# A change to a kernel

A Trainium2 kernel in raw Bass. Each change is traced through the code before it is run; then its result is given, and at the end why.

## The inputs

From the reference program:

~~~python
kernel_name = 'mk_flamingo_gated_d1_seqx_r8_3669c9'
~~~

The reference program's inputs, by name, type and shape:

~~~text
x: float32 [32, 128, 128]
ctx_1024: float32 [32, 120, 128]
mask_SxS2_ik0: int32 [128, 120]
g_xattn: float32 [1]
g_ffn: float32 [1]
L0_xattn_Wq: float32 [128, 128]
L0_xattn_bq: float32 [128]
L0_xattn_Wk: float32 [128, 128]
L0_xattn_bk: float32 [128]
L0_xattn_Wv: float32 [128, 128]
L0_xattn_bv: float32 [128]
L0_xattn_Wo: float32 [128, 128]
L0_xattn_bo: float32 [128]
L0_ffn_gate_w: float32 [128, 8]
L0_ffn_gate_b: float32 [8]
L0_ffn_w1: float32 [8, 128, 512]
L0_ffn_b1: float32 [8, 512]
L0_ffn_w2: float32 [8, 512, 128]
L0_ffn_b2: float32 [8, 128]
~~~

## The kernel

This version passes the check below. Parts that the changes do not touch are left out, as marked.

~~~python
from contextlib import ExitStack
import concourse.bass as bass
from concourse import mybir
F32 = mybir.dt.float32
F32R = mybir.dt.float32r
I32 = mybir.dt.int32
U32 = mybir.dt.uint32
ALU = mybir.AluOpType
ACT = mybir.ActivationFunctionType
AX_X = mybir.AxisListType.X
B, LQ, D = 32, 128, 128
LK = 120
NH, DK = 16, 8
NE, FF = 8, 512
NC = FF // 128
GB = 4
NG = B // GB
HG = 4
NHG = NH // HG
NP = GB * NHG
TOK = GB * LQ
KEYS = GB * LK
EPS = 1e-5
MASKED = -1e30
NR = GB * NG + 6
EXTRAS = {0: (("V", 0), ("C", 1)), 1: (("K", 1), ("PROJ", -1)),
          2: (("Z", 1), ("Q", 1)), 3: (("Z2", -1), ("GATE", -1))}
FIRST = ("C", "K", "Z", "Q", "V")
SB = (5, 1, 2)
NB = len(SB)
SB0 = [sum(SB[:b]) for b in range(NB)]
LAST = [SB0[b] + SB[b] for b in range(NB)]
TS = 256
TH = TS // 128
FULL = [(2 * n * TOK - NE * (TS - 1)) // TS for n in LAST[:-1]]
HS = 128
SINGLES = NE + 1
PAIRED = ((2 * NG * TOK + NE * (HS - 1)) // HS - SINGLES + 1) // 2
NTB = [n - b for n, b in zip(FULL + [PAIRED], [0] + FULL)] + [SINGLES]
UNIT = [TS] * NB + [HS]
NPH = len(NTB)
NTM = max(NTB)
CAP = NG * TOK
NJ = CAP // TS
ROWS = NE * CAP + NE * TS
W_B1 = FF + NC * D
W_B2 = W_B1 + NC
WROW = W_B2 + D
NW = 6
NZ = 6
ROUTE_1, ROUTE = 4, 17
R_COUNT = 10
R_POS = 13
NTAB = 13
ZW, Z_TOK, Z_EXP = D + 4, D, D + 1
NYO = 10
NDP = NYO + 6
TRASH = 2 + NDP * TS
UB = GB // 2
NU = B // UB
NYG = 6
NPT = 8
ZROW = 8 * ZW
NIT = 48
LEAD = TH + 1
OPENING = ((-2, (0, 1)), (-1, (2,)))
CA = NC // TH
PAIRS = 4
DRAIN_PAIRS = {32: 4, 33: 3, 34: 3, 35: 2, 36: 2, 37: 2}
NEVER = 10 ** 6
def tile_order():
    pairs = NTB[NB - 1]
    run = -(-pairs // ((SINGLES + 1) // 2))
    order, single = [(b, i) for b in range(NB - 1) for i in range(NTB[b])], 0
    for i in range(pairs):
        order.append((NB - 1, i))
        if i % run == run - 1:
            two = range(single, min(single + 2, SINGLES))
            order += [(NB, c) for c in two]
            single += len(two)
    return order + [(NB, c) for c in range(single, SINGLES)]
TILES = tile_order()
NT = len(TILES)
def halves(n):
    return UNIT[TILES[n][0]] // HS
HALF = [(n, r) for n in range(NT) for r in range(halves(n))]
NH2 = len(HALF)
HALF0 = [HALF.index((n, 0)) for n in range(NT)] + [NH2]
SUBS = 2 * (NH2 + TH)
def round_plan():
    subs, k, j = {}, B, 0
    while j < SUBS and k < NR:
        n = 2 * DRAIN_PAIRS.get(k, PAIRS)
        subs[k] = list(range(j, min(j + n, SUBS)))
        j, k = j + n, k + 1
    return subs
PLAN = round_plan()
OPEN = B - 1
ROUND_OF = {j: k for k, js in PLAN.items() for j in js}
PLANNED = len(ROUND_OF)
FIRST_SUB = min(PLAN, default=B)
LAST_U = min(NHG * (FIRST_SUB - 1) + 1, NHG * B - 1)
STEPS = [o[0] for o in OPENING] + list(range(SUBS // 2))
STEP = {i: m for m, i in enumerate(STEPS)}
def rows_in(i):
    if i < 0:
        return dict(OPENING)[i]
    return (i + LEAD,) if i + LEAD < NH2 else ()
def rows_out(i):
    return i - TH if i >= TH else None
def chunks(i):
    n, r = HALF[i]
    each = NC // halves(n)
    return range(r * each, (r + 1) * each)
ZT_THROUGH = [sum(1 for i in STEPS[:m + 1] if rows_in(i)) for m in range(len(STEPS))]
YO_THROUGH = [sum(1 for i in STEPS[:m + 1] if rows_out(i) is not None) for m in range(len(STEPS))]
H_THROUGH = [sum(len(chunks(i)) for i in range(a + 1)) for a in range(NH2)]
STEP_OF_ROWS = {q: m for m, i in enumerate(STEPS) for q in rows_in(i)}
def late_u(a):
    return a % 2 == 0
def in_u(n):
    return n % 2 == 1 and n <= LAST_U
def prior_t(n):
    return max([m for m in range(max(n - 3, 0), n) if in_u(m) == in_u(n)], default=-1)
def sb_of(F):
    return max(b for b in range(NB) if SB0[b] <= F)
def entries_of(k):
    G, p = divmod(k, GB)
    found = []
    for one in EXTRAS[p]:
        F = G + one[1] if one else -1
# ... lines 132 to 138 left out
def riding(F):
    return ("RANK", F) not in ENTRY
def entry_order():
    order = [(name, 0) for name in FIRST]
    for k in range(NR):
        order += [key for key in entries_of(k) if key]
    return {key: n for n, key in enumerate(order)}
ENTRY = entry_order()
def rank_with(k):
    G, p = divmod(k + 1, GB)
    return G - 2 if p == 1 and 0 <= G - 2 < NG and riding(G - 2) else None
def at(group, per_group, k):
    return group * per_group + k
def wait(eng, sem, value):
    if value > 0:
        eng.wait_ge(sem, value)
def build(nc, x, ctx, mask, g_x, g_f, wq, bq, wk, bk, wv, bv, wo, bo, gate_w, gate_b, w1, b1, w2, b2,
          ident, sel, iota, hmask, out):
    with ExitStack() as es:
        def sb(name, shape, dt=F32):
            return es.enter_context(nc.sbuf_tensor(name, shape, dt))
        def ps(name):
            return es.enter_context(nc.psum_tensor(name, [128, 512], F32))
        def sem(name):
            return es.enter_context(nc.semaphore(name))
        zs = nc.dram_tensor("zs", [ROWS, ZW], F32, kind="Internal").ap()
        res = nc.dram_tensor("res", [TRASH + 2 * B * LQ, D], F32, kind="Internal").ap()
        wpk = nc.dram_tensor("wpk", [NE, 128, WROW], F32, kind="Internal").ap()
        b2d = nc.dram_tensor("b2d", [NE, D], F32, kind="Internal").ap()
        X = sb("X", [128, B, D])
        ctx_sb = sb("ctx_sb", [LK, B, D])
        I = sb("I", [128, 128])
# ... lines 171 to 185 left out
        hm = sb("hm", [128, HG])
# ... lines 187 to 209 left out
        eps4 = sb("eps4", [128, GB])
        mhalf4 = sb("mhalf4", [128, GB])
        stat1 = sb("stat1", [128, GB, 6])
        mv1 = sb("mv1", [128, NG, GB, 2])
        rstd1 = sb("rstd1", [128, NG, 2, GB])
# ... lines 215 to 217 left out
        z1 = sb("z1", [128, GB, D])
# ... lines 219 to 221 left out
        Q = sb("Q", [128, 2, TOK])
        Kb = sb("Kb", [128, 2, HG, KEYS])
        Kt = sb("Kt", [128, KEYS])
        Vm = sb("Vm", [LK, 2, GB * HG, NHG * (32 + DK)])
        oneV = sb("oneV", [LK, NHG, 32])
        nmax = sb("nmax", [128, 4, HG])
        P = sb("P", [128, 4, HG, LK])
        PT = sb("PT", [LK, NPT, HG * LQ])
        orec = sb("orec", [128, LQ])
        OT = sb("OT", [128, 2, TOK])
# ... lines 232 to 245 left out
        CU = sb("CU", [128, B + 1, NE], F32R)
# ... lines 247 to 266 left out
        tab = sb("tab", [128, NPH, 2, NTM], I32)
        wbuf = sb("wbuf", [128, NW, WROW])
        zin = sb("zin", [128, NZ, TH, ZW])
        zT = sb("zT", [128, 2, TS])
        H = sb("H", [128, 2, NC, TS])
        yo = sb("yo", [128, NYO, TH, D])
        dpos = sb("dpos", [128, NDP, TH], U32)
        dsum = sb("dsum", [128, NDP, TH])
        own_i = sb("own_i", [128, NDP * TH], I32)
        own = sb("own", [128, NDP, TH])
        yg = sb("yg", [128, NYG, UB, 2, D])
        spare = sb("spare", [128, 1])
        Sb = [ps(f"S{g}") for g in range(NHG)]
        Tb = ps("T")
        Eb = ps("E")
        Ob = ps("O")
        Ub = ps("U")
        in_begin = sem("in_begin")
        in_id = sem("in_id")
        in_first = sem("in_first")
        in_mask = sem("in_mask")
        in_wv = sem("in_wv")
        in_const = sem("in_const")
        in_x = [sem(f"in_x{r}") for r in range(2)]
        in_ctx = [sem(f"in_ctx{r}") for r in range(3)]
# ... lines 292 to 299 left out
        const_done = sem("const_done")
        bvo_ready = sem("bvo_ready")
        e_ready = sem("e_ready")
        e_free = sem("e_free")
        s_ready = sem("s_ready")
        s_free = sem("s_free")
        ln1_step = sem("ln1_step")
        rstd1_done = sem("rstd1_done")
        z1_done = sem("z1_done")
        max_done = sem("max_done")
        t_ready = sem("t_ready")
        pt_act = sem("pt_act")
        pt_dve = sem("pt_dve")
        pv_done = sem("pv_done")
        kb_done = sem("kb_done")
        kb_first = sem("kb_first")
        o_free = sem("o_free")
        orec_done = sem("orec_done")
        xb_done = sem("xb_done")
        ln2_step = sem("ln2_step")
        rstd2_done = sem("rstd2_done")
        z2_done = sem("z2_done")
        b2p_ready = sem("b2p_ready")
        route_step = sem("route_step")
        rank_read = sem("rank_read")
        ediff_done = sem("ediff_done")
        pw_step = sem("pw_step")
        table_step = sem("table_step")
        tot_read = sem("tot_read")
# ... lines 329 to 344 left out
        N_FIRST = 16 * 5
        N_CONST = 16 * 9
        N_WPK = 16 * (NE + 3)
        X_PARTS = ((GB, 2 * GB), (2 * GB, B))
        C_PARTS = ((0, GB), (GB, 2 * GB), (2 * GB, B))
        def group_x(G):
            return X[:, G * GB:(G + 1) * GB, :]
        def batch_x(G, i):
            return X[:, G * GB + i, :]
        def bank(*key):
            return Sb[ENTRY[key]] if ENTRY[key] < NHG else Eb
        def ranked(eng, F):
            if riding(F):
                eng.wait_ge(rank_read, sum(1 for f in range(F + 1) if riding(f)))
            else:
                freed(eng, "RANK", F)
        def ready(eng, *key):
            eng.wait_ge(e_ready, ENTRY[key] + 1)
        def freed(eng, *key):
            eng.wait_ge(e_free, ENTRY[key] + 1)
        def copied(eng, n):
            if n >= 0 and n % NHG >= 2:
                eng.wait_ge(pt_act, 2 * (n // NHG) + n % NHG - 1)
            elif n >= 0:
                eng.wait_ge(pt_dve, 2 * (n // NHG) + n % NHG + 1)
        def t_bank(n):
            return Ub if in_u(n) else Tb
        def u_bank(a):
            return Tb if late_u(a) else Ub
        def y_bank(m):
            return Sb[m % 2]
        def sent(r, n):
            return 16 * sum(halves(m) for m in range(r, n, NYO))
        def stored(eng):
            for r in range(NYO):
                wait(eng, y_out[r], sent(r, NT))
        def table_ready(eng, ph):
            eng.wait_ge(table_step, NTAB * (ph + 1))
        def zt_part(q):
            return zT[:, q // 2 % 2, q % 2 * HS:q % 2 * HS + HS]
        def h_part(q):
            return slice(q % 2 * HS, q % 2 * HS + HS)
        def unit_x(u):
            return X[:, u * UB:(u + 1) * UB, :]
# ... lines 389 to 421 left out
            def load_w(n):
                ph, i = TILES[n]
                wait(sp, yo_done, HALF0[max(n - NW + 1, 0)])
                if i == 0:
                    table_ready(sp, ph)
                e = sp.value_load(tab[0:1, ph, 1, i:i + 1], min_val=0, max_val=NE - 1)
                sp.dma_start(wbuf[:, n % NW, :], wpk[bass.ds(e, 1)].squeeze(0)).then_inc(w_in[n % NW], 16)
            def load_z(n):
                ph, i = TILES[n]
                if i == 0:
                    table_ready(sp, ph)
                    for q in range(2):
                        sp.wait_ge(scat[q], 16 * 2 * GB * ((LAST[min(ph, NB - 1)] + 1 - q) // 2))
                if n >= NZ:
                    sp.wait_ge(zt_done, ZT_THROUGH[STEP_OF_ROWS[HALF0[n - NZ + 1] - 1]])
                row = sp.value_load(tab[0:1, ph, 0, i:i + 1], min_val=0, max_val=ROWS - UNIT[ph])
                sp.dma_start(zin[:, n % NZ, 0:halves(n), :], zs[bass.ds(row, UNIT[ph])].rearrange("(h p) d -> p h d", p=128)
                             ).then_inc(z_in[n % NZ], 16)
            def load_results(u):
                if u >= NYG:
                    sp.wait_ge(comb_done, u - NYG + 1)
                sp.dma_start(yg[:, u % NYG, :, :, :].rearrange("p i k d -> p (i k) d"),
                             res[TRASH:].rearrange("(p c) d -> p c d", p=LQ)[:, 2 * UB * u:2 * UB * (u + 1), :]
                             ).then_inc(yg_in[u % NYG], 16)
            def result(u):
                sp.wait_ge(comb_done, u + 1)
                sp.dma_start(out[u * UB:(u + 1) * UB].rearrange("b q d -> q b d"), unit_x(u)).then_inc(out_done, 16)
# ... lines 449 to 468 left out
        def _(pe):
            mm = nc.tensor.matmul
            def entry(*key):
                if ENTRY[key] >= len(FIRST):
                    pe.wait_ge(e_free, ENTRY[key])
                return bank(*key)
            def z_entry(G):
                a = entry("Z", G)
                pe.wait_ge(z1_done, G + 1)
                for i in range(GB):
                    last = nc.tensor.transpose(a[:, i * LQ:(i + 1) * LQ], z1[:, i, :], I[:])
                last.then_inc(e_ready, 1)
            def c_entry(G):
                a = entry("C", G)
                pe.wait_ge(in_ctx[min(G, 2)], 16)
                for i in range(GB):
                    last = nc.tensor.transpose(a[:, i * LK:(i + 1) * LK], ctx_sb[:, G * GB + i, :], I[0:LK, 0:LK])
                last.then_inc(e_ready, 1)
            def k_entry(G):
                a = entry("K", G)
                freed(pe, "C", G)
                mm(a[:, 0:KEYS], wk_sb[:].rearrange("p g r -> p (g r)"), cT[:], start=True, stop=True).then_inc(e_ready, 1)
            def q_entry(G):
                a = entry("Q", G)
                freed(pe, "Z", G)
                mm(a[:], wq_sb[:].rearrange("p g r -> p (g r)"), z1T[:], start=True, stop=True).then_inc(e_ready, 1)
            def v_entry(G):
                a = entry("V", G)
                freed(pe, "C", G)
                for i in range(GB):
                    last = mm(a[0:LK, i * D:(i + 1) * D], cT[:, i * LK:(i + 1) * LK], wv_sb[:], start=True, stop=True)
                last.then_inc(e_ready, 1)
            def add_mask(n):
                if n < NHG:
                    freed(pe, FIRST[n], 0)
                else:
                    pe.wait_ge(s_free, n - NHG + 1)
                mm(Sb[n % NHG][:, 0:HG * LK].rearrange("p (j k) -> p j k", j=HG), I_r[:],
                   mb_r[:].unsqueeze(1).broadcast_to((128, HG, LK)), start=True, stop=False)
            def scores(k):
                G, i = divmod(k, GB)
                if i == 0:
                    freed(pe, "Q", G)
                    pe.wait_ge(kb_done, G + 1)
                    pe.wait_ge(kb_first, 1)
                for g in range(NHG):
                    r = slice(32 * g, 32 * g + 32)
                    mm(Sb[g][:, 0:HG * LK].rearrange("p (j k) -> p j k", j=HG), Q[r, G % 2, i * LQ:(i + 1) * LQ],
                       Kb[r, G % 2, :, i * LK:(i + 1) * LK], start=False, stop=True,
                       tile_position=(32 * g, 0)).then_inc(s_ready, 1)
            def transposes(n):
                pe.wait_ge(s_free, n + 1)
                copied(pe, prior_t(n))
                for j in range(HG):
                    last = nc.tensor.transpose(t_bank(n)[0:LK, j * LQ:(j + 1) * LQ], P[:, n % 4, j, :], I[:])
                last.then_inc(t_ready, 1)
# ... lines 525 to 536 left out
            def sums(k):
                for g in range(NHG):
                    for j in range(HG):
                        last = mm(Ob[32 * j:32 * j + 32, LQ:2 * LQ], oneV[:, g, :],
                                  PT[:, (NHG * k + g) % NPT, j * LQ:(j + 1) * LQ],
                                  start=(g == 0), stop=(g == NHG - 1), tile_position=(0, 32 * j))
                F = rank_with(k)
                if F is not None:
                    last = ranks(F, Ob[:, 2 * LQ:512])
                last.then_inc(pv_done, 1)
            def proj_entry(G):
                a = entry("PROJ", G)
                pe.wait_ge(o_free, at(G, GB, GB) + 1)
                for i in range(GB):
                    last = mm(a[:, i * D:(i + 1) * D], OT[:, G % 2, i * LQ:(i + 1) * LQ], wo_sb[:], start=True, stop=True)
                last.then_inc(e_ready, 1)
            def z2_entry(F):
                a = entry("Z2", F)
                pe.wait_ge(z2_done, F + 1)
                for i in range(GB):
                    last = nc.tensor.transpose(a[:, i * LQ:(i + 1) * LQ], z2[:, F % 2, i, 0:D], I[:])
                last.then_inc(e_ready, 1)
            def gate_entry(F):
                a = entry("GATE", F)
                freed(pe, "Z2", F)
                for i in range(GB):
                    last = mm(a[:, i * NE:(i + 1) * NE], z2T[:, i * LQ:(i + 1) * LQ], wg_sb[:], start=True, stop=True)
                last.then_inc(e_ready, 1)
            def ranks(F, a):
                c0 = F * GB
                pe.wait_ge(route_step, at(F, ROUTE, R_COUNT))
                mm(a[:, 0:GB * NE], tri[:], Mh[:].rearrange("p i e -> p (i e)"), start=True, stop=False)
                last = mm(a[:, 0:GB * NE], ones[:], CU[:, c0:c0 + GB, :].rearrange("p i e -> p (i e)"), start=False,
                          stop=True)
                if F + 1 in LAST:
                    last = mm(a[:, GB * NE:(GB + 1) * NE], ones[:], CU[:, c0 + GB, :], start=True, stop=True)
                return last
            def rank_entry(F):
                a = entry("RANK", F)
                ranks(F, a).then_inc(e_ready, 1)
# ... lines 577 to 594 left out
            def y_step(i):
                m = STEP[i]
                y = y_bank(m)
                if m >= 2:
                    wait(pe, yo_done, YO_THROUGH[m - 2])
                    wait(pe, zt_done, ZT_THROUGH[m - 2])
                else:
                    pe.wait_ge(s_free, NHG * (B - 1) + m + 1)
                q = rows_out(i)
                if q is not None:
                    n = HALF[q][0]
                    pe.wait_ge(h_done, H_THROUGH[HALF0[n + 1] - 1])
                    for c in range(NC):
                        last = mm(y[:, 2 * 128:3 * 128], H[:, q // 2 % 2, c, h_part(q)],
                                  wbuf[:, n % NW, FF + c * D:FF + (c + 1) * D], start=(c == 0), stop=(c == NC - 1))
                for q in rows_in(i):
                    n, h = HALF[q]
                    c0 = 3 if i != OPENING[0][0] else 2 + q % 2
                    pe.wait_ge(z_in[n % NZ], 16 * (n // NZ + 1))
                    last = nc.tensor.transpose(y[:, c0 * 128:(c0 + 1) * 128], zin[:, n % NZ, h, 0:D], I[:])
                last.then_inc(y_ready, 1)
            def pair(keys):
                for j in keys:
                    i, q = divmod(j, 2)
                    if q == 1:
                        y_step(i)
                    elif i < NH2:
                        first_product(i)
            def round_(k):
                ks = PLAN.get(k, [])
                old, new = 0 <= k - 1 < B, k + 1 < B
                first, second = entries_of(k)
                if first:
                    entries[first[0]](first[1])
                if old:
                    values(k - 1)
                    sums(k - 1)
                for g in range(NHG):
                    pair(ks[2 * g:2 * g + 2])
                    if new:
                        add_mask(NHG * (k + 1) + g)
                    if k < B:
                        transposes(NHG * k + g)
                    if g == 1 and second:
                        entries[second[0]](second[1])
                if k == 0:
                    pe.wait_ge(prep_dve, 16)
                    pe.wait_ge(b2t_done, 1)
                    mm(Ob[:, 0:D], bvb[:], wo_sb[:], start=True, stop=True).then_inc(bvo_ready, 1)
                if new:
                    scores(k + 1)
                if k == OPEN:
                    for i, _ in OPENING:
                        y_step(i)
            pe.wait_ge(in_id, 16)
            c_entry(0)
            pe.wait_ge(in_first, N_FIRST)
            k_entry(0)
            z_entry(0)
            pe.wait_ge(prep_dve, 5)
            add_mask(0)
            add_mask(1)
            q_entry(0)
            add_mask(2)
            add_mask(3)
            scores(0)
            pe.wait_ge(in_wv, 16)
            v_entry(0)
            pe.wait_ge(in_const, N_CONST)
            nc.tensor.transpose(Ob[0:NE, D:2 * D], b2_sb[:], I[:]).then_inc(b2p_ready, 1)
            for k in range(NR):
# ... lines 666 to 668 left out
        def _(act):
            def exps(n):
                act.wait_ge(max_done, n + 1)
                wait(act, t_ready, n - 3)
                a = Sb[n % NHG]
                for j in range(HG):
                    ins = nc.scalar.activation(P[:, n % 4, j, :], a[:, j * LK:(j + 1) * LK], ACT.Exp,
                                               bias=nmax[:, n % 4, j:j + 1])
                ins.then_inc(s_free, 1)
            def copy_pt(n):
                act.wait_ge(t_ready, n + 1)
                wait(act, pv_done, n // NHG - 1)
                nc.scalar.copy(PT[:, n % NPT, :], t_bank(n)[0:LK, :]).then_inc(pt_act, 1)
            def evict(name, G):
                key = (name, G)
                a = bank(*key)
                if name == "Z":
                    ready(act, *key)
                    nc.scalar.copy(z1T[:], a[:]).then_inc(e_free, 1)
                elif name == "V":
                    ready(act, *key)
                    if G == 0:
                        act.wait_ge(const_done, 3)
                    nc.scalar.copy(Vm[:, G % 2, :, :].rearrange("p b (g c) -> p (b g) c", g=NHG)[:, :, 0:DK],
                                   a[0:LK, :].rearrange("p (h d) -> p h d", d=DK)).then_inc(e_free, 1)
                elif name == "C":
                    ready(act, *key)
                    nc.scalar.copy(cT[:], a[:, 0:KEYS]).then_inc(e_free, 1)
                elif name == "K":
                    ready(act, *key)
                    wait(act, kb_done, G)
                    nc.scalar.activation(Kt[:], a[:, 0:KEYS], ACT.Identity, bias=bkn[:, 0:1]).then_inc(e_free, 1)
                elif name == "Z2":
                    ready(act, *key)
                    nc.scalar.copy(z2T[:], a[:]).then_inc(e_free, 1)
                elif name == "Q":
                    ready(act, *key)
                    nc.scalar.activation(Q[:, G % 2, :], a[:], ACT.Identity, bias=bqn[:, 0:1]).then_inc(e_free, 1)
            def hidden(a):
                n = HALF[a][0]
                act.wait_ge(u_ready, a + 1)
                q = (HALF0[n + 1] - 1 if halves(n) == TH else a) - 2 * TH
                if q >= 0:
                    act.wait_ge(y_ready, STEP[q + TH] + 1)
                w = halves(n) * HS
                for c, h in enumerate(chunks(a)):
                    half = H[:, a // 2 % 2, h, :] if halves(n) == TH else H[:, a // 2 % 2, h, h_part(a)]
                    nc.scalar.activation(half, u_bank(a)[:, c * w:(c + 1) * w], ACT.Relu,
                                         bias=wbuf[:, n % NW, W_B1 + h:W_B1 + h + 1]).then_inc(h_done, 1)
            def pair(keys):
                for j in keys:
                    if j % 2 == 0 and j // 2 < NH2:
                        hidden(j // 2)
            def round_(k):
                ks = PLAN.get(k, [])
                G, p = divmod(k, GB)
                first, second = entries_of(k)
                if k < B:
                    exps(NHG * k)
                pair(ks[0:1])
                if k < B:
                    exps(NHG * k + 1)
                if first:
                    evict(*first)
                if k == 0:
                    evict("V", 0)
                    act.wait_ge(in_const, N_CONST)
                    nc.scalar.activation(tx[:], gx[:], ACT.Tanh).then_inc(tanh_done, 1)
                    nc.scalar.activation(tf[:], gf[:], ACT.Tanh).then_inc(tanh_done, 1)
                    act.wait_ge(b2p_ready, 1)
                    nc.scalar.copy(b2t[:], Ob[0:NE, D:2 * D]).then_inc(b2t_done, 1)
                if k < B:
                    exps(NHG * k + 2)
                pair(ks[2:3])
                if k < B:
                    exps(NHG * k + 3)
                if second:
                    evict(*second)
                pair(ks[4:5])
                if k < B:
                    copy_pt(NHG * k + 2)
                    copy_pt(NHG * k + 3)
                pair(ks[6:7])
                if p == 0 and 0 <= G - 2 < NG:
                    act.wait_ge(route_step, at(G - 2, ROUTE, ROUTE_1))
                    nc.scalar.activation(ediff[:], diff[:], ACT.Exp).then_inc(ediff_done, 1)
            evict("C", 0)
            act.wait_ge(prep_dve, 3)
            evict("K", 0)
            evict("Z", 0)
            evict("Q", 0)
            for k in range(NR):
                round_(k)
            pair(range(PLANNED, SUBS))
            for u in range(NU):
                act.wait_ge(yg_in[u % NYG], 16 * (u // NYG + 1))
                for i in range(u * UB, (u + 1) * UB):
                    G, r = divmod(i, GB)
                    second = yg[:, u % NYG, i % UB, 1, :]
                    ins = nc.scalar.activation(second, second, ACT.Copy, scale=pw[:, G, 1, r:r + 1])
                ins.then_inc(weighed, 1)
        @block.gpsimd
        def _(pool):
            def rstd(mv, r, done, G):
                nc.gpsimd.tensor_tensor(r[:, 0, :], mv[:, :, 1], eps4[:], ALU.add).then_inc(done, 1)
                pool.wait_ge(done, at(G, 2, 1))
                nc.gpsimd.tensor_tensor(r[:, 1, :], r[:, 0, :], mhalf4[:], ALU.pow).then_inc(done, 1)
            def normalise(dst, G, mv, r, done, r_done, batches=range(GB)):
                pool.wait_ge(r_done, at(G, 2, 2))
                for i in batches:
                    ins = nc.gpsimd.tensor_scalar(dst[:, i, :], batch_x(G, i), mv[:, i, 0:1], r[:, 1, i:i + 1],
                                                  ALU.subtract, ALU.mult)
                if batches[-1] == GB - 1:
                    ins.then_inc(done, 1)
            def masked_keys(G, heads):
                if heads[0] == 0:
                    freed(pool, "K", G)
                    if G >= 2:
                        pool.wait_ge(s_ready, NP * (G - 1))
                for j in heads:
                    ins = nc.gpsimd.tensor_scalar(Kb[:, G % 2, j, :], Kt[:], hm[:, j:j + 1], None, ALU.mult)
                if heads[-1] == HG - 1:
                    ins.then_inc(kb_done, 1)
            def residual_base(G):
                if G >= 1:
                    freed(pool, "PROJ", G - 1)
                nc.gpsimd.tensor_tensor(xb[:], group_x(G), bo_sb[:].unsqueeze(1).broadcast_to((128, GB, D)),
                                        ALU.add).then_inc(xb_done, 1)
            def behind_sums(k):
                if 1 <= k <= B:
                    pool.wait_ge(pv_done, k)
            def scatter(F, part, parts):
                if part == 0:
                    if F == 0:
                        pool.wait_ge(zs_clear, 16)
                    pool.wait_ge(z2_done, F + 1)
                    pool.wait_ge(route_step, at(F, ROUTE, R_POS))
                for i in range(GB):
                    for k in range(2):
# ... lines 808 to 812 left out
            def scatter_out(i):
                q = rows_out(i)
                if q is None:
                    return
                n, h = HALF[q]
                pool.wait_ge(yo_done, q + 1)
                nc.gpsimd.indirect_dma_start(
                    out=res, out_offset=bass.IndirectOffsetOnAxis(ap=dpos[:, n % NDP, h:h + 1], axis=0),
                    in_=yo[:, n % NYO, h, :], in_offset=None).then_inc(y_out[n % NYO], 16)
            def half(F, n):
                if 0 <= F < NG - 1:
                    scatter(F, n, 2 * GB)
            def queries(G, batches):
                if 2 <= G < NG:
                    normalise(z1, G, mv1[:, G], rstd1[:, G], z1_done, rstd1_done, batches)
            def keys(G, j):
                if G < NG:
                    masked_keys(G, (j,))
            def rows(F):
                if 0 <= F < NG:
                    pool.wait_ge(ln2_step, at(F, 2, 2))
                    rstd(mv2[:], rstd2[:], rstd2_done, F)
                    if F >= 2:
                        pool.wait_ge(scat[F % 2], 16 * 2 * GB * (F // 2))
                    normalise(z2[:, F % 2, :, 0:D], F, mv2[:], rstd2[:], z2_done, rstd2_done)
            def round_(k):
                G, p = divmod(k, GB)
                if p == 0 and k < B:
                    if G >= 1:
                        ready(pool, "Z", G)
                    queries(G + 1, (0, 1))
                    behind_sums(k)
                    half(G - 3, 2)
                    queries(G + 1, (2,))
                    half(G - 3, 3)
                    queries(G + 1, (3,))
                    half(G - 3, 4)
                elif p == 1 and k < B:
                    behind_sums(k)
                    half(G - 3, 5)
                    keys(G + 1, 0)
                    half(G - 3, 6)
                    keys(G + 1, 1)
                    half(G - 3, 7)
                elif p == 2 and k < B:
                    rows(G - 1)
                    keys(G + 1, 2)
                elif p == 3 and k < B:
                    keys(G + 1, 3)
                    behind_sums(k)
                    half(G - 2, 0)
                    residual_base(G)
                    half(G - 2, 1)
                    if G + 2 < NG:
                        pool.wait_ge(ln1_step, at(G + 2, 2, 2))
                        rstd(mv1[:, G + 2], rstd1[:, G + 2], rstd1_done, G + 2)
                else:
                    if k == B:
                        behind_sums(k)
                        for n in range(2, 2 * GB):
                            half(G - 3, n)
                    elif k == B + 1:
                        rows(G - 1)
                    elif k == B + 2:
                        for n in range(2 * GB):
                            half(G - 2, n)
                    elif k == B + 5:
                        for part in range(GB):
                            scatter(G - 2, part, GB)
                for j in PLAN.get(k - 1, []) + (PLAN[k] if k == NR - 1 else []):
                    if j % 2:
                        scatter_out(j // 2)
            nc.gpsimd.memset(eps4[:], EPS)
            nc.gpsimd.memset(mhalf4[:], -0.5)
            nc.gpsimd.iota(it_i[:], pattern=[[1, NIT]], base=0, channel_multiplier=0).then_inc(prep_pool, 1)
            nc.gpsimd.iota(tri_i[:], pattern=[[1, 128]], base=0, channel_multiplier=-1).then_inc(prep_pool, 1)
            nc.gpsimd.iota(tok_i[:], pattern=[[2, B]], base=TRASH, channel_multiplier=2 * B)
            nc.gpsimd.iota(own_i[:], pattern=[[128, NDP * TH]], base=2, channel_multiplier=1).then_inc(prep_pool, 1)
            nc.gpsimd.memset(zero[:], 0.0).then_inc(prep_pool, 1)
            nc.gpsimd.memset(CU[:, 0, :].bitcast(F32), 0.0)
            nc.gpsimd.memset(z2[:, :, :, D:ZW], 0.0)
            nc.gpsimd.memset(oneV[:], 0.0).then_inc(const_done, 1)
            pool.wait_ge(const_done, 1)
            for g in range(NHG):
                nc.gpsimd.memset(oneV[:, g, DK * g:DK * g + DK], 1.0)
            pool.wait_ge(ln1_step, at(0, 2, 2))
            rstd(mv1[:, 0], rstd1[:, 0], rstd1_done, 0)
            nc.gpsimd.memset(Vm[:, 0, :, :], 0.0).then_inc(const_done, 1)
            freed(pool, "K", 0)
            nc.gpsimd.tensor_scalar(Kb[:, 0, 0, :], Kt[:], hm[:, 0:1], None, ALU.mult).then_inc(kb_done, 1)
            nc.gpsimd.memset(Vm[:, 1, :, :], 0.0).then_inc(const_done, 1)
            pool.wait_ge(ln1_step, at(1, 2, 2))
            rstd(mv1[:, 1], rstd1[:, 1], rstd1_done, 1)
            ready(pool, "Z", 0)
            normalise(z1, 1, mv1[:, 1], rstd1[:, 1], z1_done, rstd1_done)
            pool.wait_ge(prep_dve, 16)
            pool.wait_ge(o_free, 1)
            for k in range(NR):
                round_(k)
            for j in range(PLANNED, SUBS):
                if j % 2:
                    scatter_out(j // 2)
        @block.vector
        def _(dve):
            v = nc.vector
            def apart():
                v.memset(spare[0:1, :], 0.0)
            def stats(stat, mv, G, step):
                wait(dve, step, at(G, 2, 0))
                for i in range(GB):
                    ins = v.bn_stats(stat[:, i, :], batch_x(G, i))
                ins.then_inc(step, 1)
                dve.wait_ge(step, at(G, 2, 1))
                apart()
                for i in range(GB):
                    ins = v.bn_aggr(mv[:, i, :], stat[:, i, :])
                ins.then_inc(step, 1)
            def row_max(n):
                dve.wait_ge(s_ready, n + 1)
                if n >= 4:
                    dve.wait_ge(s_free, n - 3)
                v.tensor_reduce(nmax[:, n % 4, :], Sb[n % NHG][:, 0:HG * LK].rearrange("p (j k) -> p j k", j=HG),
                                AX_X, ALU.max, negate=True).then_inc(max_done, 1)
            def copy_pt(n):
                dve.wait_ge(t_ready, n + 1)
                wait(dve, pv_done, n // NHG - 1)
                v.tensor_copy(PT[:, n % NPT, :], t_bank(n)[0:LK, :]).then_inc(pt_dve, 1)
            def slots(F, a):
                ins = v.tensor_tensor(pe8[:], a[:, 0:GB * NE].rearrange("p (i e) -> p i e", i=GB),
                                      ebase[:].unsqueeze(1).broadcast_to((128, GB, NE)), ALU.add)
                if F + 1 in LAST:
                    ins = v.tensor_scalar(tot[:], a[:, GB * NE:(GB + 1) * NE],
                                          float(-HS if F + 1 == NG else 1 - TS), None, ALU.add)
                return ins
            def unload(k):
# ... lines 948 to 950 left out
                F = rank_with(k)
# ... lines 952 to 954 left out
                if i == 0 and G >= 2:
                    ready(dve, "PROJ", G - 2)
                v.tensor_tensor(OT[:, G % 2, i * LQ:(i + 1) * LQ], Ob[:, 0:LQ], orec[:], ALU.mult).then_inc(o_free, 1)
            def residual(G):
                ready(dve, "PROJ", G)
                dve.wait_ge(xb_done, G + 1)
                v.tensor_tensor(group_x(G), bank("PROJ", G)[:].rearrange("p (i d) -> p i d", i=GB), xb[:],
                                ALU.add).then_inc(e_free, 1)
            def route(F, part):
                count = [(0, 0, ROUTE_1, R_COUNT, R_COUNT, R_POS)[part]]
                def then(ins, needed=True):
                    count[0] += 1
                    ins.then_inc(route_step, 1)
                    if needed:
                        dve.wait_ge(route_step, at(F, ROUTE, count[0]))
                if part == 0:
                    ready(dve, "GATE", F)
                    v.tensor_tensor(gs[:], bank("GATE", F)[:, 0:GB * NE].rearrange("p (i e) -> p i e", i=GB),
                                    bg_sb[:].unsqueeze(1).broadcast_to((128, GB, NE)),
                                    ALU.add).then_inc(e_free, 1)
                elif part == 1:
                    freed(dve, "GATE", F)
                    apart()
                    for i in range(GB):
                        ins = v.max(top[:, i, :], gs[:, i, :])
                    then(ins)
                    apart()
                    for i in range(GB):
                        ins = v.max_index(idx[:, i, :], top[:, i, :], gs[:, i, :])
                    then(ins)
                    then(v.tensor_tensor(diff[:], top[:, :, 1], top[:, :, 0], ALU.subtract), False)
                    then(v.tensor_copy(idxf[:], idx[:, :, 0:2]))
                    assert count[0] == ROUTE_1
                elif part == 2:
                    dve.wait_ge(route_step, at(F, ROUTE, ROUTE_1))
                    c0 = F * GB
                    for k in range(2):
                        ins = v.tensor_tensor(hot[:, F, k, :, :], iota_sb[:].unsqueeze(1).broadcast_to((128, GB, NE)),
                                              idxf[:, :, k].unsqueeze(2).broadcast_to((128, GB, NE)), ALU.is_equal)
                    then(ins)
                    then(v.tensor_tensor(Mh[:], hot[:, F, 0, :, :], hot[:, F, 1, :, :], ALU.add))
                    for i in range(GB):
                        then(v.tensor_tensor(CU[:, c0 + i + 1, :], CU[:, c0 + i, :].bitcast(F32),
                                             Mh[:, i, :].bitcast(F32), ALU.add))
                    assert count[0] == R_COUNT
                elif part == 3:
                    ready(dve, "RANK", F)
                    slots(F, bank("RANK", F)).then_inc(e_free, 1)
                elif part == 4:
                    ranked(dve, F)
                    then(v.tensor_tensor(pm[:], hot[:, F, :, :, :], pe8[:].unsqueeze(1).broadcast_to((128, 2, GB, NE)), ALU.mult))
                    then(v.tensor_reduce(posf[:, F, :, :], pm[:], AX_X, ALU.add))
                    dve.wait_ge(z2_done, F + 1)
                    v.tensor_copy(z2[:, F % 2, :, Z_TOK], tokf[:, F * GB:(F + 1) * GB])
                    v.tensor_copy(z2[:, F % 2, :, Z_EXP], idxf[:, :, 0])
                    then(v.tensor_copy(posu[:, F, :, :], posf[:, F, :, :]), False)
                    assert count[0] == R_POS
                else:
                    dve.wait_ge(ediff_done, F + 1)
                    then(v.tensor_scalar(esum[:], ediff[:], 1.0, None, ALU.add))
                    then(v.reciprocal(prec[:], esum[:]))
                    then(v.tensor_scalar(pw[:, F, 0, :], prec[:], tf[:, 0:1], None, ALU.mult))
                    then(v.tensor_tensor(pw[:, F, 1, :], pw[:, F, 0, :], ediff[:], ALU.mult), False)
                    assert count[0] == ROUTE
            def table(b, part):
                nt = NTB[b]
                count = [(0, 5, 9)[part]]
                def then(ins, needed=True):
                    count[0] += 1
                    ins.then_inc(table_step, 1)
                    if needed:
                        dve.wait_ge(table_step, NTAB * b + count[0])
                if part == 0:
# ... lines 1028 to 1034 left out
                    else:
                        v.scalar_tensor_tensor(odd8[:], all8[:], float(TS), tot[:], ALU.mult, ALU.subtract).then_inc(tot_read, 1)
                        dve.wait_ge(tot_read, NB + 1)
                        v.tensor_scalar(odd8[:], odd8[:], float(HS), None, ALU.is_lt).then_inc(tot_read, 1)
# ... lines 1039 to 1063 left out
                        def kept(ins, n):
                            ins.then_inc(used_step, 1)
                            dve.wait_ge(used_step, 4 * b + n)
# ... lines 1067 to 1074 left out
            def y_step(i):
                m = STEP[i]
                y = y_bank(m)
                dve.wait_ge(y_ready, m + 1)
                rows = rows_in(i)
                if rows:
                    n, h = HALF[rows[-1]]
                    hs = halves(n)
                    if rows[0] == HALF0[n]:
                        b, c = TILES[n]
                        v.scalar_tensor_tensor(dsum[:, n % NDP, 0:hs], zin[:, n % NZ, 0:hs, Z_EXP], exf[:, b, c:c + 1],
                                               zin[:, n % NZ, 0:hs, Z_TOK], ALU.not_equal, ALU.add).then_inc(dsum_done, 1)
                    if h == hs - 1:
                        dve.wait_ge(dsum_done, n + 1)
                        v.tensor_tensor(dpos[:, n % NDP, 0:hs], dsum[:, n % NDP, 0:hs], own[:, n % NDP, 0:hs], ALU.max)
                    if rows[0] >= 2 * TH:
                        dve.wait_ge(u_ready, HALF0[HALF[rows[-1] - 2 * TH][0] + 1])
                    if len(rows) == 2:
                        ins = v.tensor_copy(zT[:, rows[0] // 2 % 2, :], y[:, 2 * 128:4 * 128])
                    else:
                        ins = v.tensor_copy(zt_part(rows[0]), y[:, 3 * 128:4 * 128])
                    ins.then_inc(zt_done, 1)
                q = rows_out(i)
                if q is not None:
                    n, h = HALF[q]
                    wait(dve, y_out[n % NYO], sent(n % NYO, n))
                    v.tensor_tensor(yo[:, n % NYO, h, :], y[:, 2 * 128:3 * 128], wbuf[:, n % NW, W_B2:WROW],
                                    ALU.add).then_inc(yo_done, 1)
            def step(keys):
                for j in keys:
                    if j % 2:
                        y_step(j // 2)
            def combine(u):
                for i in range(u * UB, (u + 1) * UB):
                    G, r = divmod(i, GB)
                    dve.wait_ge(yg_in[u % NYG], 16 * (u // NYG + 1))
                    v.scalar_tensor_tensor(batch_x(G, r), yg[:, u % NYG, i % UB, 0, :], pw[:, G, 0, r:r + 1], batch_x(G, r),
                                           ALU.mult, ALU.add).then_inc(comb_first, 1)
                dve.wait_ge(comb_first, UB * (u + 1))
                dve.wait_ge(weighed, u + 1)
                v.tensor_tensor(unit_x(u), unit_x(u), yg[:, u % NYG, :, 1, :], ALU.add).then_inc(comb_done, 1)
            done = [0]
            def made(ins, needed=True):
                done[0] += 1
                ins.then_inc(prep_dve, 1)
                if needed:
                    dve.wait_ge(prep_dve, done[0])
            def round_(k):
# ... lines 1123 to 1141 left out
                if k == 0:
                    dve.wait_ge(bvo_ready, 1)
                    v.scalar_tensor_tensor(bo_sb[:], Ob[:, 0:D], mtmp[:, 3:4], bo_sb[:], ALU.mult, ALU.add).then_inc(o_free, 1)
                    dve.wait_ge(in_x[0], 16)
                    stats(stat1, mv1[:, 1], 1, ln1_step)
# ... lines 1147 to 1174 left out
                    table(sb_of(G - 2), 2)
                if k + 2 < NG:
                    if k == 0:
                        dve.wait_ge(in_x[1], 16)
                    stats(stat1, mv1[:, k + 2], k + 2, ln1_step)
                if p == 3 and 0 <= G - 1 < NG:
                    route(G - 1, 1)
                if k == OPEN:
                    for i, _ in OPENING:
                        y_step(i)
            taken = {"PROJ": residual,
                     "GATE": lambda F: route(F, 0), "RANK": lambda F: route(F, 3)}
            dve.wait_ge(in_begin, 16)
            isq = 1.0 / float(DK) ** 0.5
            stats(stat1, mv1[:, 0], 0, ln1_step)
            dve.wait_ge(in_id, 16)
            made(v.tensor_copy(I_r[:], I[:]), False)
            dve.wait_ge(in_first, N_FIRST)
            made(v.tensor_scalar(wq_sb[:], wq_sb[:], isq, None, ALU.mult), False)
            for g in range(NHG):
                r = slice(32 * g, 32 * g + 32)
                v.tensor_scalar(bqn[r, :], bq_raw[r, g:g + 1], isq, None, ALU.mult)
                ins = v.tensor_copy(bkn[r, :], bk_raw[r, g:g + 1])
            made(ins)
            dve.wait_ge(rstd1_done, 2)
            for i in range(GB):
                ins = v.tensor_scalar(z1[:, i, :], batch_x(0, i), mv1[:, 0, i, 0:1], rstd1[:, 0, 1, i:i + 1], ALU.subtract, ALU.mult)
            ins.then_inc(z1_done, 1)
            dve.wait_ge(in_mask, 16)
            made(v.tensor_scalar(mbias[:], mask_i[:], 0.0, MASKED, ALU.is_equal, ALU.mult))
            made(v.tensor_copy(mb_r[:], mbias[:]), False)
            freed(dve, "K", 0)
            for j in range(1, HG):
                ins = v.tensor_scalar(Kb[:, 0, j, :], Kt[:], hm[:, j:j + 1], None, ALU.mult)
            ins.then_inc(kb_first, 1)
            made(v.tensor_reduce(mtmp[:, 0:1], mbias[:], AX_X, ALU.max))
            made(v.tensor_scalar(mtmp[:, 1:2], mtmp[:, 0:1], 0.0, None, ALU.is_equal))
            made(v.reciprocal(mtmp[:, 2:3], mtmp[:, 1:2]))
            made(v.tensor_tensor(mtmp[:, 3:4], mtmp[:, 1:2], mtmp[:, 2:3], ALU.mult), False)
            dve.wait_ge(prep_pool, 4)
            v.memset(one_f[:], 1.0)
            v.tensor_copy(tokf[:], tok_i[:])
            v.tensor_copy(own[:].rearrange("p n h -> p (n h)"), own_i[:])
            made(v.tensor_copy(it[:], it_i[:]))
            made(v.tensor_copy(ones[:], one_f[:]), False)
            made(v.tensor_scalar(tri[:], tri_i[:], 0.0, None, ALU.is_gt), False)
            v.memset(first[:], 1.0)
            v.memset(used[:], 0.0)
            v.tensor_scalar(ebase[:], it[:, 0:NE], float(CAP), float(TS), ALU.mult, ALU.add)
            v.tensor_scalar(jt[:], it[:, 0:NJ], float(TS), None, ALU.mult)
            made(v.tensor_tensor(upto[:], it[:, 0:NE].unsqueeze(1).broadcast_to((128, NE, NE)),
                                 it[:, 0:NE].unsqueeze(2).broadcast_to((128, NE, NE)), ALU.is_le))
            dve.wait_ge(const_done, 3)
            for k in range(NR):
                round_(k)
            for j in range(PLANNED, SUBS):
                step([j])
                if j % 2 and j // 2 - PLANNED // 2 < 3:
                    table(NB, j // 2 - PLANNED // 2)
            for u in range(NU):
                combine(u)
def kernel(x, ctx_1024, mask_SxS2_ik0, g_xattn, g_ffn, L0_xattn_Wq, L0_xattn_bq, L0_xattn_Wk, L0_xattn_bk,
           L0_xattn_Wv, L0_xattn_bv, L0_xattn_Wo, L0_xattn_bo, L0_ffn_gate_w, L0_ffn_gate_b, L0_ffn_w1,
           L0_ffn_b1, L0_ffn_w2, L0_ffn_b2):
    import numpy as np
# ... lines 1240 to 1243 left out
    def stacked(w):
        return np.ascontiguousarray(np.transpose(np.asarray(w)[rows], (2, 0, 1)))
    def stacked_bias(b):
        return np.ascontiguousarray(np.asarray(b)[rows].T)
# ... lines 1248 to 1267 left out
    for name, v in arrays.items():
        named[f"in_{name}"] = v
        args.append(nc.dram_tensor(f"in_{name}", v.shape, mybir.dt.from_np(v.dtype), kind="ExternalInput").ap())
    out = nc.dram_tensor("out_0", (B, LQ, D), F32, kind="ExternalOutput").ap()
# ... lines 1272 to 1275 left out
~~~

## The check

Each version is built for the chip and then run in the instruction-level simulator with its race detector on. The run must end, and the outputs must be finite and agree with the reference within bounds. A version can fail by a data race, a semaphore race, a deadlock, NaN or inf, wrong values, a read of memory that it has not written, or a refusal by the build. The simulator fills memory that was never written with NaN and refuses most reads of bytes that still belong to an earlier tile.

## Change 1, to the kernel above

~~~diff
--- before.py
+++ after.py
@@ -25,7 +25,7 @@
 NR = GB * NG + 6
 EXTRAS = {0: (("V", 0), ("C", 1)), 1: (("K", 1), ("PROJ", -1)),
           2: (("Z", 1), ("Q", 1)), 3: (("Z2", -1), ("GATE", -1))}
-FIRST = ("C", "K", "Z", "Q", "V")
+FIRST = ("C", "Z", "K", "Q", "V")
 SB = (5, 1, 2)
 NB = len(SB)
 SB0 = [sum(SB[:b]) for b in range(NB)]
@@ -60,6 +60,7 @@
 NU = B // UB
 NYG = 6
 NPT = 8
+WARM = 4
 ZROW = 8 * ZW
 NIT = 48
 LEAD = TH + 1
@@ -276,6 +277,7 @@
         own = sb("own", [128, NDP, TH])
         yg = sb("yg", [128, NYG, UB, 2, D])
         spare = sb("spare", [128, 1])
+        warm = sb("warm", [128, 512])
         Sb = [ps(f"S{g}") for g in range(NHG)]
         Tb = ps("T")
         Eb = ps("E")
@@ -313,6 +315,7 @@
         pv_done = sem("pv_done")
         kb_done = sem("kb_done")
         kb_first = sem("kb_first")
+        warm_set = sem("warm_set")
         o_free = sem("o_free")
         orec_done = sem("orec_done")
         xb_done = sem("xb_done")
@@ -646,11 +649,14 @@
                 if k == OPEN:
                     for i, _ in OPENING:
                         y_step(i)
+            pe.wait_ge(warm_set, 1)
+            for n in range(WARM):
+                mm(Tb[:], warm[:, 0:128], warm[:], start=True, stop=True)
             pe.wait_ge(in_id, 16)
             c_entry(0)
+            z_entry(0)
             pe.wait_ge(in_first, N_FIRST)
             k_entry(0)
-            z_entry(0)
             pe.wait_ge(prep_dve, 5)
             add_mask(0)
             add_mask(1)
@@ -687,8 +693,8 @@
                     nc.scalar.copy(z1T[:], a[:]).then_inc(e_free, 1)
                 elif name == "V":
                     ready(act, *key)
-                    if G == 0:
-                        act.wait_ge(const_done, 3)
+                    if G < 2:
+                        act.wait_ge(const_done, 2 + G)
                     nc.scalar.copy(Vm[:, G % 2, :, :].rearrange("p b (g c) -> p (b g) c", g=NHG)[:, :, 0:DK],
                                    a[0:LK, :].rearrange("p (h d) -> p h d", d=DK)).then_inc(e_free, 1)
                 elif name == "C":
@@ -753,9 +759,11 @@
                     act.wait_ge(route_step, at(G - 2, ROUTE, ROUTE_1))
                     nc.scalar.activation(ediff[:], diff[:], ACT.Exp).then_inc(ediff_done, 1)
             evict("C", 0)
+            evict("Z", 0)
             act.wait_ge(prep_dve, 3)
             evict("K", 0)
-            evict("Z", 0)
+            act.wait_ge(e_free, ENTRY["K", 0] + 1)
+            nc.scalar.activation(Kb[:, 0, HG - 1, :], Kt[:], ACT.Copy, scale=hm[:, HG - 1:HG]).then_inc(kb_first, 1)
             evict("Q", 0)
             for k in range(NR):
                 round_(k)
@@ -884,22 +892,21 @@
                         scatter_out(j // 2)
             nc.gpsimd.memset(eps4[:], EPS)
             nc.gpsimd.memset(mhalf4[:], -0.5)
+            nc.gpsimd.memset(oneV[:], 0.0).then_inc(const_done, 1)
+            nc.gpsimd.memset(Vm[:, 0, :, :], 0.0).then_inc(const_done, 1)
             nc.gpsimd.iota(it_i[:], pattern=[[1, NIT]], base=0, channel_multiplier=0).then_inc(prep_pool, 1)
             nc.gpsimd.iota(tri_i[:], pattern=[[1, 128]], base=0, channel_multiplier=-1).then_inc(prep_pool, 1)
             nc.gpsimd.iota(tok_i[:], pattern=[[2, B]], base=TRASH, channel_multiplier=2 * B)
             nc.gpsimd.iota(own_i[:], pattern=[[128, NDP * TH]], base=2, channel_multiplier=1).then_inc(prep_pool, 1)
+            pool.wait_ge(ln1_step, at(0, 2, 2))
+            rstd(mv1[:, 0], rstd1[:, 0], rstd1_done, 0)
             nc.gpsimd.memset(zero[:], 0.0).then_inc(prep_pool, 1)
             nc.gpsimd.memset(CU[:, 0, :].bitcast(F32), 0.0)
             nc.gpsimd.memset(z2[:, :, :, D:ZW], 0.0)
-            nc.gpsimd.memset(oneV[:], 0.0).then_inc(const_done, 1)
             pool.wait_ge(const_done, 1)
             for g in range(NHG):
                 nc.gpsimd.memset(oneV[:, g, DK * g:DK * g + DK], 1.0)
-            pool.wait_ge(ln1_step, at(0, 2, 2))
-            rstd(mv1[:, 0], rstd1[:, 0], rstd1_done, 0)
-            nc.gpsimd.memset(Vm[:, 0, :, :], 0.0).then_inc(const_done, 1)
-            freed(pool, "K", 0)
-            nc.gpsimd.tensor_scalar(Kb[:, 0, 0, :], Kt[:], hm[:, 0:1], None, ALU.mult).then_inc(kb_done, 1)
+            pool.wait_ge(kb_done, 1)
             nc.gpsimd.memset(Vm[:, 1, :, :], 0.0).then_inc(const_done, 1)
             pool.wait_ge(ln1_step, at(1, 2, 2))
             rstd(mv1[:, 1], rstd1[:, 1], rstd1_done, 1)
@@ -1184,11 +1191,16 @@
                         y_step(i)
             taken = {"PROJ": residual,
                      "GATE": lambda F: route(F, 0), "RANK": lambda F: route(F, 3)}
+            v.memset(warm[:], 0.0).then_inc(warm_set, 1)
             dve.wait_ge(in_begin, 16)
             isq = 1.0 / float(DK) ** 0.5
             stats(stat1, mv1[:, 0], 0, ln1_step)
             dve.wait_ge(in_id, 16)
             made(v.tensor_copy(I_r[:], I[:]), False)
+            dve.wait_ge(rstd1_done, 2)
+            for i in range(GB):
+                ins = v.tensor_scalar(z1[:, i, :], batch_x(0, i), mv1[:, 0, i, 0:1], rstd1[:, 0, 1, i:i + 1], ALU.subtract, ALU.mult)
+            ins.then_inc(z1_done, 1)
             dve.wait_ge(in_first, N_FIRST)
             made(v.tensor_scalar(wq_sb[:], wq_sb[:], isq, None, ALU.mult), False)
             for g in range(NHG):
@@ -1196,17 +1208,13 @@
                 v.tensor_scalar(bqn[r, :], bq_raw[r, g:g + 1], isq, None, ALU.mult)
                 ins = v.tensor_copy(bkn[r, :], bk_raw[r, g:g + 1])
             made(ins)
-            dve.wait_ge(rstd1_done, 2)
-            for i in range(GB):
-                ins = v.tensor_scalar(z1[:, i, :], batch_x(0, i), mv1[:, 0, i, 0:1], rstd1[:, 0, 1, i:i + 1], ALU.subtract, ALU.mult)
-            ins.then_inc(z1_done, 1)
             dve.wait_ge(in_mask, 16)
             made(v.tensor_scalar(mbias[:], mask_i[:], 0.0, MASKED, ALU.is_equal, ALU.mult))
             made(v.tensor_copy(mb_r[:], mbias[:]), False)
             freed(dve, "K", 0)
-            for j in range(1, HG):
+            for j in range(HG - 1):
                 ins = v.tensor_scalar(Kb[:, 0, j, :], Kt[:], hm[:, j:j + 1], None, ALU.mult)
-            ins.then_inc(kb_first, 1)
+            ins.then_inc(kb_done, 1)
             made(v.tensor_reduce(mtmp[:, 0:1], mbias[:], AX_X, ALU.max))
             made(v.tensor_scalar(mtmp[:, 1:2], mtmp[:, 0:1], 0.0, None, ALU.is_equal))
             made(v.reciprocal(mtmp[:, 2:3], mtmp[:, 1:2]))
@@ -1224,7 +1232,7 @@
             v.tensor_scalar(jt[:], it[:, 0:NJ], float(TS), None, ALU.mult)
             made(v.tensor_tensor(upto[:], it[:, 0:NE].unsqueeze(1).broadcast_to((128, NE, NE)),
                                  it[:, 0:NE].unsqueeze(2).broadcast_to((128, NE, NE)), ALU.is_le))
-            dve.wait_ge(const_done, 3)
+            dve.wait_ge(const_done, 1)
             for k in range(NR):
                 round_(k)
             for j in range(PLANNED, SUBS):
~~~

### Trace

1. Hunks in order.
 - `FIRST` becomes C, Z, K, Q, V. This moves `ENTRY`, the banks and the `e_ready`/`e_free` counts.
 - `WARM`, the buffer `warm` [128, 512] and the semaphore `warm_set` are added.
 - PE gets four warm matmuls into `Tb`, and `z_entry(0)` moves before `k_entry(0)`.
 - ACT's V eviction waits for `const_done` 2 + G when G < 2, where it waited for 3 when G = 0.
 - ACT evicts Z before K, then writes `Kb[:, 0, 3]` and increments `kb_first`.
 - Pool moves the zeroing of `oneV` and `Vm[:, 0]` forward, moves `rstd` forward, drops its `Kb` product and waits for `kb_done` 1 before clearing `Vm[:, 1]`.
 - DVE fills `warm`, moves the z1 block forward, makes heads 0 to 2 of `Kb` and increments `kb_done`. Its last `const_done` wait falls from 3 to 1.

2. Entry order. ENTRY is C 0, Z 1, K 2, Q 3, V 4, so the banks are S0, S1, S2, S3, Eb. PE issues c, z, k, q, v, which brings `e_ready` to 1 through 5 in that order. ACT evicts C, Z, K, Q, then V in round 0, so `e_free` rises in the same order. `k_entry` waits for C freed (1), `q_entry` for Z freed (2), and `add_mask(0..3)` for `e_free` 1 to 4. `add_mask(2)` needs K freed, which needs only `prep_dve` 3 and the K product. Each wait matches the eviction that it names.

3. Is there a start-up cycle? DVE `stats` gives `ln1_step` 2. Pool then runs `rstd`, giving `rstd1_done` 2, after memsets and iotas that wait for nothing. DVE makes z1, then waits for `in_first`. PE's `z_entry(0)` needs `z1_done` 1. Pool waits for `kb_done` 1, which DVE gives after `freed(dve, "K", 0)`; ACT's K eviction needs `prep_dve` 3, which DVE gives earlier. No cycle appears.

4. Warm matmuls. DVE writes all of `warm` and then increments `warm_set`; PE waits for 1. The output is 512 fp32 columns, exactly one bank. `transposes(0)` is the next printed user of `Tb`, on the same engine, and the readers wait for `t_ready`. The operands are SBUF fp32 and the output is PSUM, so they are legal.

5. `kb_done` and `kb_first`. For group 0 DVE alone gives `kb_done` 1. Pool's first increment, for group 1, comes after its own `pool.wait_ge(kb_done, 1)`, so the two sources are ordered. `kb_first` has one increment, from ACT, and `scores(0)` waits for both. ACT reads `Kt` after `act.wait_ge(e_free, ENTRY["K", 0] + 1)` = 3, which follows the write. K of group 1 overwrites `Kt` after `wait(act, kb_done, 1)`, covering DVE's reads. `hm` was already read at this point behind K freed; its load line is left out.

6. `const_done`. The increments are zeroed `oneV` 1, zeroed `Vm[:, 0]` 2, zeroed `Vm[:, 1]` 3, all from Pool in order. V of group 0 waits for 2 and V of group 1 for 3, so each waits for the half of `Vm` that it writes. That part holds.

7. What else did the old waits carry? In the old text the stores `nc.gpsimd.memset(oneV[:, g, DK * g:DK * g + DK], 1.0)` came before `const_done` 2 and before Pool's `kb_done` 1. In the new text they come after `const_done` 2 and before only `const_done` 3. Their reader is `sums(k)`: `mm(Ob[...], oneV[:, g, :], PT[...])`, first run as `sums(0)` in PE's round 1. Which wait orders them now?

8. Follow PE's waits up to `sums(0)`.
 - `scores(0)`: `kb_done` 1 is now DVE's, `kb_first` 1 is ACT's. Neither depends on the ones.
 - V freed: ACT waited for `const_done` 2, given by the `Vm[:, 0]` memset, several Pool instructions before the ones.
 - `prep_dve` 16 includes DVE's `prep_pool` 4, whose last increment is on `memset(zero)`, also before the ones.
 - DVE's last set-up wait is now `const_done` 1, the zeroing.
 - `z1_done` 1 is DVE's, and `rstd1_done` 2 comes from before the ones.
 - Round 0: `transposes` waits for `s_free`; `c_entry(1)` waits for `e_free` and `in_ctx`; `b2t_done` is ACT's.
 - Round 1: `k_entry(1)` waits for C of group 1 freed, again ACT.

9. Do Pool's later increments reach PE before then? After the ones Pool gives `const_done` 3, `rstd1_done` 3 and 4, then `z1_done` 2. `const_done` 3 is awaited by ACT only at V of group 1, in round 4. `z1_done` 2 is awaited by `z_entry(1)`, which `EXTRAS[2]` puts in round 2. Both are later than `sums(0)` in round 1. `kb_done` 2 comes from `keys` in Pool's rounds 1 to 3 and is needed by `scores(4)`.

10. Could an unseen line close it? `values`, `unload` and part of DVE's `round_` are left out; they are unchanged by the diff. No printed wait covers the ones. The finding is an unordered write by Pool and read by PE on `oneV`. On time alone the ones would usually land first, so values need not suffer, but nothing orders the accesses.

11. Remaining places. `rstd` for group 0 reads `eps4` with only `ln1_step` awaited, where the old text had already waited for `const_done` 1. The Trainium skill's GPSIMD reference says that a wait is needed when a Pool instruction reads partitions another core wrote; here each core reads its own partitions, so the chip is safe by that text. Whether the detector asks for a wait is not shown. The `CU` and `z2` clears also lost cover from DVE's wait, but DVE first needs them after `z2_done`, a later Pool increment. `z1` is rewritten by Pool for group 1 after `ready(pool, "Z", 0)`, now `e_ready` 2, matching the new order.

12. Weighing. Order, deadlock and `kb_done` hold. The open place is the set of ones in `oneV`, which lost the semaphores that published them before `sums(0)`. The forecast is a data race on `oneV` between Pool's memsets and PE's first `sums`; an unseen wait is the remaining doubt.

Verdict before the run: it fails with a data race (chance of passing: 12 in 100).

### Result

The version failed with a data race.

~~~text
RaceCondition: Single-core race (core 0)
READ(eps4) without proper synchronization with prior op WRITE(eps4) which is Pool instruction #5, but this READ is only synchronized with Pool instructions through #4.
Prior Instruction I-6489 :  PL Memset out=[dt.float32@eps4_set:[[4, 128], [1, 4]]] mode=Const constant=925353388 
Current Instruction I-6498 :  PL TensorTensor wait:S[ln1_step]>=2 out=[dt.float32@rstd1_set:[[64, 128], [1, 4]]] in=[dt.float32@mv1_set+1:[[64, 128], [2, 4]], dt.float32@eps4_set:[[4, 128], [1, 4]]] op=AluOpType.add  update:S[rstd1_done]++1
~~~

## Trying a fix

The message names the Pool TensorTensor of `rstd(mv1[:, 0], ...)`, which reads `eps4` with only `ln1_step` 2 awaited. The `eps4` memset is Pool instruction 5; the read is synchronised through 4. The change moved `rstd` above `pool.wait_ge(const_done, 1)`, the wait that used to prove both constant memsets finished. Step 11 saw the place but left it open. A repair must put that wait before `rstd`. The same moves left the ones in `oneV` after `const_done` 2, as steps 7 to 10 found. Writing them between the wait and the `Vm[:, 0]` memset lets `const_done` 2 publish them: ACT awaits it before evicting V, and `entry("C", 1)` in PE's round 0 awaits that eviction before `sums(0)`. Both early moves of the change survive.

~~~diff
--- before.py
+++ after.py
@@ -894,4 +894,7 @@
             nc.gpsimd.memset(mhalf4[:], -0.5)
             nc.gpsimd.memset(oneV[:], 0.0).then_inc(const_done, 1)
+            pool.wait_ge(const_done, 1)
+            for g in range(NHG):
+                nc.gpsimd.memset(oneV[:, g, DK * g:DK * g + DK], 1.0)
             nc.gpsimd.memset(Vm[:, 0, :, :], 0.0).then_inc(const_done, 1)
             nc.gpsimd.iota(it_i[:], pattern=[[1, NIT]], base=0, channel_multiplier=0).then_inc(prep_pool, 1)
@@ -904,7 +907,4 @@
             nc.gpsimd.memset(CU[:, 0, :].bitcast(F32), 0.0)
             nc.gpsimd.memset(z2[:, :, :, D:ZW], 0.0)
-            pool.wait_ge(const_done, 1)
-            for g in range(NHG):
-                nc.gpsimd.memset(oneV[:, g, DK * g:DK * g + DK], 1.0)
             pool.wait_ge(kb_done, 1)
             nc.gpsimd.memset(Vm[:, 1, :, :], 0.0).then_inc(const_done, 1)
~~~

The increment to 1 follows both constant memsets, so the moved wait covers `eps4` and `mhalf4`. The ones now precede the increment to 2, which reaches PE through ACT's V eviction. All counts stay the same, and the wait needs only an earlier Pool instruction, so no cycle arises. Remaining doubt: the repeated warm writes to `Tb`, and left-out lines that may have leaned on DVE's old wait for 3. Neither shows a concrete fault. Chance of passing: 83 in 100.

The patched version passed the check.

The run confirms that the patched version has no reported race and ends with right values; it was not run on a chip. The patch cures the `eps4` fault by the check's rule. The wait need not be that very one, as the try says it must: before `rstd`, a wait for `prep_pool` 1, which a later Pool instruction gives, would cover the `eps4` memset as well. The `Vm[:, 0]` clear now stands behind the wait and the ones. No run reported `oneV`, so that part is not proven alone. Its path through `c_entry(1)` in round 0 is likely and not certain, since `entries_of` is partly left out.

## Why change 1 failed

The rule that decides comes from the message: program order on Pool does not count, and a wait or an explicit drain must cover the write. Before the change, `pool.wait_ge(const_done, 1)` stood ahead of this `rstd` call and protected the read. `mhalf4` stayed covered in every version, because `pool.wait_ge(done, at(G, 2, 1))` follows a later Pool instruction.

The GPSIMD reference requires a wait when another core wrote the partitions. Here both accesses cover the same 128, so each core reads its own share, and seven Pool instructions stand between: likely only the checker objects. Not run on a chip.

The trace in hindsight. It reached the outcome by a wrong cause. Step 12 is false where it makes the ones in `oneV` the open place and forecasts that the run fails there: the report names `eps4`. Step 11 met the true place but left it at "Whether the detector asks for a wait is not shown"; the message settles that it does.

The `oneV` race of steps 7 to 10 is likely real in the failing version, but no run reported it, and it rested on the left-out `values`, `unload` and part of `round_`. The patched version likely does not have it: its ones precede `const_done` 2, which ACT awaits before evicting V. Steps 5 and 6 hold.

To carry over. When a Pool instruction moves above a Pool semaphore wait, list every earlier Pool write that the wait published, constants included, and check that each reader still stands behind a wait covering it: this race detector flags Pool after Pool through SBUF.
